# Startup of the fused attention and FFN kernel: weight and gain loads regrouped over queues and semaphores, gamma product moved, TensorE warm-up matmuls added

A Trainium2 kernel in raw Bass, reviewed for correctness before it was run.

## The reference

~~~python
import numpy as np
import jax
import jax.numpy as jnp
def _softmax(x, axis=-1):
    return jax.nn.softmax(x, axis=axis)
def _gelu(x):
    return jax.nn.gelu(x, approximate=True)
def _silu(x):
    return jax.nn.silu(x)
def _sigmoid(x):
    return jax.nn.sigmoid(x)
def _layernorm(x, axis=-1, eps=1e-05):
    m = jnp.mean(x, axis=axis, keepdims=True)
    v = jnp.var(x, axis=axis, keepdims=True)
    return (x - m) / jnp.sqrt(v + eps)
def _scatter_add(tgt, idx, src, axis=0):
    return tgt.at[idx].add(src)
def _segment_sum(src, seg, n):
    return jax.ops.segment_sum(src, seg, n)
kernel_name = 'mk_xattn_ffn_d1_seqx_r4_6fd75a'
def setup_inputs(seed: int=0):
    np.random.seed(seed)
    _w = jnp.asarray
    def _rec_inputs():
        import jax
        import jax.numpy as jnp
        _rk = jax.random.key(seed)
        x = -1.394e-06 + 0.9999 * jax.random.normal(jax.random.fold_in(_rk, 1), (1, 2048, 256), jnp.float32)
        _lenS = 2048 - jax.random.randint(jax.random.fold_in(_rk, 7), (1,), 0, max(1, 2048 // 4) + 1, jnp.int32)
        _lenS2 = 1601 - jax.random.randint(jax.random.fold_in(_rk, 8), (1,), 0, max(1, 1601 // 4) + 1, jnp.int32)
        _ctx_1024P = jax.random.normal(jax.random.fold_in(_rk, 11), (1, 16, 256), jnp.float32)
        _ctx_1024c = jax.random.dirichlet(jax.random.fold_in(_rk, 511), 0.3 * jnp.ones((16,), jnp.float32), (1, 1601))
        _ctx_1024t = jnp.einsum('bsk,bkd->bsd', _ctx_1024c, _ctx_1024P)
        _ctx_1024t = _ctx_1024t * jax.lax.rsqrt(jnp.mean(jnp.square(_ctx_1024t)) + 1e-12) * 0.953939
        ctx_1024 = -0.000392918 + 0.999932 * (_ctx_1024t + 0.3 * jax.random.normal(jax.random.fold_in(_rk, 611), (1, 1601, 256), jnp.float32))
        _validS = jnp.arange(2048)[None, :] < _lenS[:, None]
        _validS2 = jnp.arange(1601)[None, :] < _lenS2[:, None]
        _causal = jnp.tril(jnp.ones((2048, 2048), dtype=bool))
        mask_BxS2_bk0 = jnp.logical_not(jnp.broadcast_to(_validS2[:, :], (1, 1601)))
        return (x, ctx_1024, mask_BxS2_bk0)
    x, ctx_1024, mask_BxS2_bk0 = _rec_inputs()
    def _L0_xattn_setup():
        import jax, jax.numpy as jnp
        import numpy as np
        DIM = 256
        DIM_LATENT = 256
        DIM_HEAD = 64
        INNER = max(DIM, DIM_LATENT)
        HEADS = INNER // DIM_HEAD
        SCALE = DIM_HEAD ** (-0.5)
        LN_EPS = 1e-05
        RMS_EPS = 1e-08
        def layernorm(x, g, b):
            mu = jnp.mean(x, axis=-1, keepdims=True)
            var = jnp.mean(jnp.square(x - mu), axis=-1, keepdims=True)
            return (x - mu) * jax.lax.rsqrt(var + LN_EPS) * g + b
        def rmsnorm(x, gamma):
            n = jnp.linalg.norm(x, axis=-1, keepdims=True) * x.shape[-1] ** (-0.5)
            return x / jnp.maximum(n, RMS_EPS) * gamma
        key = jax.random.key(seed)
        ks = jax.random.split(key, 8)
        b, n, nl = (8, 512, 128)
        x = jax.random.normal(ks[0], (b, n, DIM), dtype=jnp.float32)
        latents = jax.random.normal(ks[1], (b, nl, DIM_LATENT), dtype=jnp.float32)
        mask = jax.random.randint(ks[2], (b, n), 0, 2).astype(bool)
        init = lambda k, shape, fan_in: jax.random.normal(k, shape, jnp.float32) * fan_in ** (-0.5)
        return {'x': x, 'latents': latents, 'mask': mask, 'ln_x_g': jnp.ones((DIM,), jnp.float32), 'ln_x_b': jnp.zeros((DIM,), jnp.float32), 'ln_l_g': jnp.ones((DIM_LATENT,), jnp.float32), 'ln_l_b': jnp.zeros((DIM_LATENT,), jnp.float32), 'q_gamma': jnp.ones((DIM_HEAD,), jnp.float32), 'k_gamma': jnp.ones((DIM_HEAD,), jnp.float32), 'W_q': init(ks[3], (DIM_LATENT, INNER), DIM_LATENT), 'W_kv': init(ks[4], (DIM, 2 * INNER), DIM), 'W_out': init(ks[5], (INNER, DIM_LATENT), INNER), 'b_out': jnp.zeros((DIM_LATENT,), jnp.float32)}
    _L0_xattn_all = _L0_xattn_setup()
    _L0_xattn_in = {k: v for k, v in _L0_xattn_all.items() if k in ('ln_x_g', 'ln_x_b', 'ln_l_g', 'ln_l_b', 'q_gamma', 'k_gamma', 'W_q', 'W_kv', 'W_out', 'b_out')}
    del _L0_xattn_all
    def _L0_ffn_setup():
        import jax, jax.numpy as jnp
        import numpy as np
        B, S, D_MODEL, D_HIDDEN = (4, 512, 256, 1024)
        def act_quant(x):
            scale = 127.0 / jnp.clip(jnp.max(jnp.abs(x), axis=-1, keepdims=True), 1e-05)
            return jnp.clip(jnp.round(x * scale), -128, 127) / scale
        def weight_quant(w):
            scale = 1.0 / jnp.clip(jnp.mean(jnp.abs(w)), 1e-05)
            return jnp.clip(jnp.round(w * scale), -1, 1) / scale
        def bit_linear(x, w):
            xq = x + jax.lax.stop_gradient(act_quant(x) - x)
            wq = w + jax.lax.stop_gradient(weight_quant(w) - w)
            return jnp.einsum('bsd,hd->bsh', xq, wq)
        def depthwise_conv1d(x_bcl, w, b):
            y = jax.lax.conv_general_dilated(x_bcl, w, window_strides=(1,), padding=[(1, 1)], dimension_numbers=('NCH', 'OIH', 'NCH'), feature_group_count=x_bcl.shape[1])
            return y + b[None, :, None]
        key = jax.random.key(seed)
        ks = jax.random.split(key, 5)
        lim1 = 1.0 / np.sqrt(D_MODEL)
        lim2 = 1.0 / np.sqrt(D_HIDDEN)
        limc = 1.0 / np.sqrt(3.0)
        return {'x': jax.random.normal(ks[0], (B, S, D_MODEL), dtype=jnp.float32), 'w1': jax.random.uniform(ks[1], (D_HIDDEN, D_MODEL), jnp.float32, -lim1, lim1), 'conv_w': jax.random.uniform(ks[2], (D_HIDDEN, 1, 3), jnp.float32, -limc, limc), 'conv_b': jax.random.uniform(ks[3], (D_HIDDEN,), jnp.float32, -limc, limc), 'w2': jax.random.uniform(ks[4], (D_MODEL, D_HIDDEN), jnp.float32, -lim2, lim2)}
    _L0_ffn_all = _L0_ffn_setup()
    _L0_ffn_in = {k: v for k, v in _L0_ffn_all.items() if k in ('w1', 'conv_w', 'conv_b', 'w2')}
    del _L0_ffn_all
    return {'x': x, 'ctx_1024': ctx_1024, 'mask_BxS2_bk0': mask_BxS2_bk0, 'L0_xattn_ln_x_g': _L0_xattn_in['ln_x_g'], 'L0_xattn_ln_x_b': _L0_xattn_in['ln_x_b'], 'L0_xattn_ln_l_g': _L0_xattn_in['ln_l_g'], 'L0_xattn_ln_l_b': _L0_xattn_in['ln_l_b'], 'L0_xattn_q_gamma': _L0_xattn_in['q_gamma'], 'L0_xattn_k_gamma': _L0_xattn_in['k_gamma'], 'L0_xattn_W_q': _L0_xattn_in['W_q'], 'L0_xattn_W_kv': _L0_xattn_in['W_kv'], 'L0_xattn_W_out': _L0_xattn_in['W_out'], 'L0_xattn_b_out': _L0_xattn_in['b_out'], 'L0_ffn_w1': _L0_ffn_in['w1'], 'L0_ffn_conv_w': _L0_ffn_in['conv_w'], 'L0_ffn_conv_b': _L0_ffn_in['conv_b'], 'L0_ffn_w2': _L0_ffn_in['w2']}
def reference(x, ctx_1024, mask_BxS2_bk0, L0_xattn_ln_x_g, L0_xattn_ln_x_b, L0_xattn_ln_l_g, L0_xattn_ln_l_b, L0_xattn_q_gamma, L0_xattn_k_gamma, L0_xattn_W_q, L0_xattn_W_kv, L0_xattn_W_out, L0_xattn_b_out, L0_ffn_w1, L0_ffn_conv_w, L0_ffn_conv_b, L0_ffn_w2):
    import jax
    import jax.numpy as jnp
    def _L0_xattn_ref(x, latents, mask, ln_x_g, ln_x_b, ln_l_g, ln_l_b, q_gamma, k_gamma, W_q, W_kv, W_out, b_out):
        import jax, jax.numpy as jnp
        import numpy as np
        DIM = 256
        DIM_LATENT = 256
        DIM_HEAD = 64
        INNER = max(DIM, DIM_LATENT)
        HEADS = INNER // DIM_HEAD
        SCALE = DIM_HEAD ** (-0.5)
        LN_EPS = 1e-05
        RMS_EPS = 1e-08
        def layernorm(x, g, b):
            mu = jnp.mean(x, axis=-1, keepdims=True)
            var = jnp.mean(jnp.square(x - mu), axis=-1, keepdims=True)
            return (x - mu) * jax.lax.rsqrt(var + LN_EPS) * g + b
        def rmsnorm(x, gamma):
            n = jnp.linalg.norm(x, axis=-1, keepdims=True) * x.shape[-1] ** (-0.5)
            return x / jnp.maximum(n, RMS_EPS) * gamma
        b, n, _ = x.shape
        nl = latents.shape[1]
        xn = layernorm(x, ln_x_g, ln_x_b)
        ln = layernorm(latents, ln_l_g, ln_l_b)
        q = ln @ W_q
        kv = jnp.concatenate([xn @ W_kv, ln @ W_kv], axis=1)
        k, v = (kv[..., :INNER], kv[..., INNER:])
        to_heads = lambda t: t.reshape(t.shape[0], t.shape[1], HEADS, DIM_HEAD).transpose(0, 2, 1, 3)
        q, k, v = (to_heads(q), to_heads(k), to_heads(v))
        qn = rmsnorm(q, q_gamma) * SCALE
        kn = rmsnorm(k, k_gamma)
        sim = jnp.einsum('bhid,bhjd->bhij', qn, kn)
        full_mask = jnp.pad(mask, ((0, 0), (0, nl)), constant_values=True)
        neg = -jnp.finfo(sim.dtype).max
        sim = jnp.where(full_mask[:, None, None, :], sim, neg)
        attn = jax.nn.softmax(sim.astype(jnp.float32), axis=-1).astype(sim.dtype)
        out = jnp.einsum('bhij,bhjd->bhid', attn, v)
        out = out.transpose(0, 2, 1, 3).reshape(b, nl, INNER)
        return out @ W_out + b_out
    def _L0_ffn_ref(x, w1, conv_w, conv_b, w2):
        import jax, jax.numpy as jnp
        import numpy as np
        B, S, D_MODEL, D_HIDDEN = (4, 512, 256, 1024)
        def act_quant(x):
            scale = 127.0 / jnp.clip(jnp.max(jnp.abs(x), axis=-1, keepdims=True), 1e-05)
            return jnp.clip(jnp.round(x * scale), -128, 127) / scale
        def weight_quant(w):
            scale = 1.0 / jnp.clip(jnp.mean(jnp.abs(w)), 1e-05)
            return jnp.clip(jnp.round(w * scale), -1, 1) / scale
        def bit_linear(x, w):
            xq = x + jax.lax.stop_gradient(act_quant(x) - x)
            wq = w + jax.lax.stop_gradient(weight_quant(w) - w)
            return jnp.einsum('bsd,hd->bsh', xq, wq)
        def depthwise_conv1d(x_bcl, w, b):
            y = jax.lax.conv_general_dilated(x_bcl, w, window_strides=(1,), padding=[(1, 1)], dimension_numbers=('NCH', 'OIH', 'NCH'), feature_group_count=x_bcl.shape[1])
            return y + b[None, :, None]
        h = bit_linear(x, w1)
        h = depthwise_conv1d(h.transpose(0, 2, 1), conv_w, conv_b)
        h = h.transpose(0, 2, 1)
        h = jax.nn.silu(h)
        return bit_linear(h, w2)
    x = x + _L0_xattn_ref(ctx_1024, _layernorm(x, axis=-1), mask_BxS2_bk0, L0_xattn_ln_x_g, L0_xattn_ln_x_b, L0_xattn_ln_l_g, L0_xattn_ln_l_b, L0_xattn_q_gamma, L0_xattn_k_gamma, L0_xattn_W_q, L0_xattn_W_kv, L0_xattn_W_out, L0_xattn_b_out)
    x = x + _L0_ffn_ref(_layernorm(x, axis=-1), L0_ffn_w1, L0_ffn_conv_w, L0_ffn_conv_b, L0_ffn_w2)
    return x
_drawn_inputs = setup_inputs
def setup_inputs(seed=0):
    import zlib
    import numpy as np
    out = dict(_drawn_inputs(seed))
    spreads = {'L0_xattn_ln_x_g': (1.0, 0.6),
     'L0_xattn_ln_x_b': (0.0, 0.411),
     'L0_xattn_ln_l_g': (1.0, 0.2),
     'L0_xattn_ln_l_b': (0.0, 0.1),
     'L0_xattn_q_gamma': (1.0, 0.6),
     'L0_xattn_k_gamma': (1.0, 0.6),
     'L0_xattn_b_out': (0.0, 0.1)}
    factors = {}
    for name, (base, spread) in spreads.items():
        noise = np.random.default_rng([zlib.crc32(name.encode()), seed]).standard_normal(out[name].shape)
        drawn = base * np.exp(spread * noise) if base else spread * noise
        out[name] = jnp.asarray(drawn.astype(out[name].dtype))
    for name, factor in factors.items():
        out[name] = (out[name] * factor).astype(out[name].dtype)
    return out
~~~

## The kernel before

This version passed the check below.

Parts that the change does not touch are left out, as marked.

~~~python
from contextlib import ExitStack
import numpy as np
import concourse.bass as bass
from concourse import mybir
ALU = mybir.AluOpType
ACT = mybir.ActivationFunctionType
AX = mybir.AxisListType
F32 = mybir.dt.float32
F16 = mybir.dt.float16
BF16 = mybir.dt.bfloat16
I32 = mybir.dt.int32
U8 = mybir.dt.uint8
P = 128
ROUND = 12582912.0
HALF_AT = 1536.0
ROUND_HALF = ROUND + float(np.array([HALF_AT], np.float16).view(np.uint16)[0])
LN_EPS = 1e-5
RMS_EPS = 1e-8
QUANT_EPS = 1e-5
MASKED = -60000.0
SAFE = 78.0
SHIFT = -4.0
SHRINK = 1.0 - 0.75 / 256.0
# ... lines 24 to 37 left out
):
    S, D = x.shape[1], x.shape[2]
    S2 = ctx_in.shape[1]
    DH = q_gamma.shape[0]
    INNER = w_q.shape[1]
    H = INNER // DH
    HID = w1.shape[0]
    T = S // P
    KD = D // P
    J = HID // P
    XP = T // 2
    CP = 2 * -(-S2 // (4 * P))
    CFULL = S2 // (2 * P)
    CREST = S2 - CFULL * 2 * P
    NT = 2 * (XP + CP)
    QUAD = 4
    HP = H // 2
    OW = DH + 1
    CHUNK = 4 * P
    NCH = S // CHUNK
    SUB = CHUNK // P
    VW = 2 * DH + 1
    BT = 2
    BC = BT * P
    NB = T // BT
    FB = 4 * P
    NF = S // FB
    FT = FB // P
# ... lines 66 to 70 left out
    with es:
        def sb(name, shape, dt):
            return es.enter_context(nc.sbuf_tensor(name, shape, dt))
        def sem(name):
            return es.enter_context(nc.semaphore(name))
        sc = [es.enter_context(nc.psum_tensor(f"sc{i}", [P, 2, 512], F32)) for i in range(2)]
        heads = es.enter_context(nc.psum_tensor("heads", [P, 2, 512], F32))
        bx = es.enter_context(nc.psum_tensor("bx", [P, 512], F32))
        by = es.enter_context(nc.psum_tensor("by", [P, 512], F32))
# ... lines 80 to 133 left out
        raw = [view(2 * 2 * INNER).rearrange("p (t g d) -> p t g d", t=2, g=2 * H) for _ in range(2)]
        sq = view(2 * 2 * INNER).rearrange("p (t g d) -> p t g d", t=2, g=2 * H)
        qkn = view(2 * 2 * INNER).rearrange("p (t g d) -> p t g d", t=2, g=2 * H)
        mu8 = view(CP * 2 * P // 4).bitcast(U8)
        at[0] = 0
# ... lines 139 to 148 left out
        dq_late = [dq16, probf[:, 2 * D:4 * D].bitcast(F16).rearrange("p (e t d) -> p e t d", e=2, t=2)]
        ot_late = [ot, probf[:, 4 * D:6 * D].rearrange("p (t k c) -> p t k c", t=2, k=KD)]
        qst = dq16[:, 0, :, 0:P]
        kqs = prob[:, 0, 0, :].bitcast(F16).rearrange("p (e c) -> p e c", e=2)
        mqs = prob[:, 0, 1, :]
        mrow = strip[:, :]
        shrow = strip[:, :].bitcast(F16).rearrange("p (h c) -> p h c", h=H)
        w1raw = xs[:, T + J:T + 2 * J, :].rearrange("p j d -> p (j d)")
        w2raw = cbuf[:, 0:KD * HID]
        wlow = [raw_.bitcast(F16) for raw_ in (w1raw, w2raw)]
        kkf = kk[:, :, :, :, :].rearrange("p g t e c -> p (g t e c)").bitcast(F32)
        vf = vs[:, :].bitcast(F32)
        ct = [f[:, n * J * FB:(n + 1) * J * FB].rearrange("p (j c) -> p j c", j=J) for f, n in ((kkf, 0), (kkf, 1), (vf, 0))]
        qf = qq[:, :, :, :].rearrange("p e g s -> p (e g s)").bitcast(F32)
        uf = [qf[:, n * HID:(n + 1) * HID] for n in range(2)]
        uq = [qf[:, 2 * HID + n * HID // 2:2 * HID + (n + 1) * HID // 2].bitcast(F16) for n in range(2)]
        ores = [cbuf[:, (2 + n) * BT * D:(3 + n) * BT * D].rearrange("p (t d) -> p t d", t=BT) for n in range(2)]
        probh = arena[:, 0:QUAD * 2 * CHUNK].bitcast(BF16).rearrange("p (k e c two) -> p k e c two", k=QUAD, e=2, two=2)[:, :, :, :, 1]
        names = """w_norm w_rest w_proj mask_in w_ffn pairs_in ident_ready consts zero_ready count_step
            count_ready scale_ready limit_ready max_ps max_step max_taken qst_ready kq_ready shift_col shift_ps
            shift_ready kb_ready col_in stats_step rstd_step rstd_ready z_ready zt_ready
            lnt_ready v_ps proj_ready raw_ready vhi_ready vlo_ready sq_ready ss_ready rms_ready qkn_ready
            qkt_ready kh_ready kl_ready qh_ready ql_ready wabs_ready wsum_ps wmean_step
            wmean_ready wround_ready wq_ready wt_ps wt_ready out_ready rec_step
            heads_done ost_ready ot_ps ot_ready y_ps xb_ready x1_ready prep_step rstd2_step
            rstd2_ready dq_ready xd_ps xd_ready h_ps edge_ps center_ready left_ready taps_done edge_step edge_done
            u_ready row_step ut_ps scale_step scale_back uscale_ready uf_ready uqt_ps uq_ready o_ps res_ready pad_done passed""".split()
        s = {n: sem(n) for n in names}
        d_x = [sem(f"x_in{i}") for i in range(XP)]
        d_c = [sem(f"c_in{i}") for i in range(CFULL + 1)]
        scores_ready = [sem(f"scores_ready{j}") for j in range(QUAD)]
        exp_done = [sem(f"exp_done{j}") for j in range(QUAD)]
        rest_ready = [sem(f"rest_ready{j}") for j in range(QUAD)]
        k_staged = [sem(f"k_staged{i}") for i in range(2)]
        q_staged = [sem(f"q_staged{i}") for i in range(HP)]
        late_step = [sem(f"late_step{i}") for i in range(2)]
        late_inverse = [sem(f"late_inverse{i}") for i in range(2)]
        late_rounded = [sem(f"late_rounded{i}") for i in range(2)]
        stored = [sem(f"stored{i}") for i in range(2)]
        block = es.enter_context(nc.Block())
        pq = bank[0].rearrange("p (t g c) -> p t g c", t=2, g=HP)
        zt = bank[1].rearrange("p (k t c) -> p k t c", k=KD, t=2)
        pqk = [[bank[2], bank[3]], [bank[6], bank[7]]]
        pv = bank[4].rearrange("p (t h d) -> p t h d", t=2, h=H)
        pk = bank[5].rearrange("p (t g c) -> p t g c", t=2, g=HP)
        hb = [bank[2], bank[3], bank[6]]
        ut = [b[:, :, :].rearrange("p b c -> p (b c)") for b in (sc[0], heads, sc[1])]
        uqt = [t[:, 0:512].bitcast(F16) for t in ut]
        ob = [bank[7][:, 0:D], bank[6][:, 0:D]]
        def edge_bank(n):
            b = bank[7][:, D:D + 2 * J] if n == 0 else bank[5][:, 0:2 * J]
            return b.rearrange("p (j e) -> p j e", e=2)
        def product_bank(n, t):
# ... lines 202 to 210 left out
        def wait(engine, name, value):
            if not isinstance(value, int) or value > 0:
                engine.wait_ge(s[name] if isinstance(name, str) else name, value)
        def quads_of(engine):
            engine.wait_ge(s["count_ready"], 1)
# ... lines 216 to 219 left out
        def projections(engine, turn, finish):
            L, C = "latent", "context"
# ... lines 222 to 225 left out
            turn(0, L, L, L, L, L, None)
            for i in range(1, XP - 4):
                turn(i, L, L, L, L, L, L)
            turn(XP - 4, C, L, L, L, L, L)
            turn(XP - 3, C, C, L, L, L, L)
            turn(XP - 2, C, C, C, L, L, L)
            turn(XP - 1, C, C, C, C, L, L)
            finish(XP - 1, L)
            nq = quads_of(engine)
            with engine.If(nq > XP // 2 + 1):
                turn(XP, C, C, C, C, C, None)
                turn(XP + 1, C, C, C, C, C, C)
                with engine.Fori(XP // 2 + 1, nq - 1) as n:
                    turn(n * 2, C, C, C, C, C, C, 0)
                    turn(n * 2 + 1, C, C, C, C, C, C, 1)
                finish(nq * 2 - 3, C)
            turn(nq * 2 - 2, None, None, None, C, C, None, 0)
            turn(nq * 2 - 1, None, None, None, None, C, C, 1)
            finish(nq * 2 - 1, C)
            return nq
        @block.sync
        def _(sp):
            sp.dma_start(xs[:, 0:2, :], xt[:, 0:2, :]).then_inc(d_x[0], 16)
            sp.dma_start(wqkv[:, :, 0:INNER], w_q.rearrange("(k p) n -> p k n", p=P)).then_inc(s["w_proj"], 16)
            sp.dma_start(wqkv[:, :, INNER:3 * INNER], w_kv.rearrange("(k p) n -> p k n", p=P)).then_inc(s["w_proj"], 16)
            for n in range(1, XP):
                sp.dma_start(xs[:, 2 * n:2 * n + 2, :], xt[:, 2 * n:2 * n + 2, :]).then_inc(d_x[n], 16)
            for n in range(CFULL):
                r0 = S2 - (n + 1) * 2 * P
                sp.dma_start(xs[:, T + 2 * n:T + 2 * n + 2, :],
                             crow[r0:r0 + 2 * P, :].rearrange("(t p) d -> p t d", p=P)).then_inc(d_c[n], 16)
            sp.wait_ge(s["zero_ready"], 1)
            for n in range(CFULL):
                sp.dma_start(mu8[64:65, n * 2 * P:(n + 1) * 2 * P], mask[:, S2 - (n + 1) * 2 * P:S2 - n * 2 * P]).then_inc(s["mask_in"], 16)
            sp.dma_start(mu8[64:65, CFULL * 2 * P:CFULL * 2 * P + CREST], mask[:, 0:CREST]).then_inc(s["mask_in"], 16)
            sp.dma_start(xs[0:CREST, T + 2 * CFULL, :], crow[0:CREST, :]).then_inc(d_c[CFULL], 16)
            sp.dma_start(wout[:, :, :], w_out.rearrange("(k p) n -> p k n", p=P)).then_inc(s["w_rest"], 16)
            with nc.allow_non_contiguous_dma(reason="a few hundred numbers, one per partition"):
                sp.dma_start(cw[:, :, :], conv_w.rearrange("(j p) a t -> p j (a t)", p=P)).then_inc(s["w_rest"], 16)
                sp.dma_start(cb[:, :], conv_b.rearrange("(j p) -> p j", p=P)).then_inc(s["w_rest"], 16)
                sp.dma_start(bout[:, :], b_out.rearrange("(a d) -> a d", a=1).to_broadcast([P, D])).then_inc(s["w_rest"], 16)
                for n in range(CFULL):
                    sp.dma_start(mcol[:, 2 * n:2 * n + 2], mask[:, S2 - (n + 1) * 2 * P:S2 - n * 2 * P].rearrange("a (t p) -> p (a t)", p=P)).then_inc(s["col_in"], 16)
                sp.dma_start(mcol[0:CREST, 2 * CFULL:2 * CFULL + 1], mask[:, 0:CREST].rearrange("a p -> p a")).then_inc(s["col_in"], 16)
            for d in d_x + d_c:
                sp.wait_ge(d, 16)
                sp.sem_inc(s["pairs_in"], 1)
            nq = quads_of(sp)
            def stage_keys(g, n, i, first=False):
                for pr in range(2):
# ... lines 276 to 279 left out
            def stage_queries(c, g):
                cols = bass.ds(c * CHUNK, CHUNK)
                sp.dma_start(qs[:, g, 0, :], qh[:, g, cols]).then_inc(q_staged[g], 16)
                sp.dma_start(qs[:, g, 1, :], ql[:, g, cols]).then_inc(q_staged[g], 16)
            sp.wait_ge(s["kl_ready"], XP)
            sp.wait_ge(s["ql_ready"], XP)
            for g in range(HP):
                stage_queries(0, g)
            stage_keys(0, 0, 0, True)
            sp.wait_ge(s["kl_ready"], nq * 2)
            sp.sem_inc(s["passed"], 1)
            sp.wait_ge(s["z_ready"], nq * 2 + 2)
            sp.sem_inc(s["passed"], 1)
            sp.dma_start(w1raw.rearrange("p (j d) -> p j d", j=J), w1.rearrange("(j p) d -> p j d", p=P)).then_inc(s["w_ffn"], 16)
            sp.dma_start(w2raw.rearrange("p (k n) -> p k n", k=KD), w2.rearrange("(k p) n -> p k n", p=P)).then_inc(s["w_ffn"], 16)
            with sp.Fori(0, NCH - 1) as c:
                for hp in range(HP):
# ... lines 297 to 315 left out
        def _(pool):
            g = nc.gpsimd
            g.memset(ident[:], 0.0).then_inc(s["ident_ready"], 1)
            pool.wait_ge(s["ident_ready"], 1)
            g.affine_select(out=ident[:], in_=ident[:], compare_op=ALU.not_equal, fill=1.0, base=0,
                            pattern=[[-1, P]], channel_multiplier=1).then_inc(s["ident_ready"], 1)
            pool.wait_ge(s["ident_ready"], 2)
            g.tensor_copy(ident16[:], ident[:]).then_inc(s["ident_ready"], 1)
            g.memset(halves[:], -0.5).then_inc(s["consts"], 1)
            g.memset(ones[:], 1.0).then_inc(s["consts"], 1)
            g.memset(one16[:], 1.0).then_inc(s["consts"], 1)
            g.memset(shifts[:, 0:1], ROUND_HALF).then_inc(s["consts"], 1)
            g.memset(shifts[:, 1:2], -HALF_AT).then_inc(s["consts"], 1)
            g.memset(shifts[:, 2:3], ROUND).then_inc(s["consts"], 1)
            pool.wait_ge(s["consts"], 6)
            def norm_scale(n, kind):
                wait(pool, "stats_step", 4 * n + 4)
# ... lines 333 to 366 left out
            def add_bias(b):
                xb = xs[:, bass.ds(b * 2, 2), :]
                g.tensor_tensor(xb, xb, bout[:, :].rearrange("p (a d) -> p a d", a=1).to_broadcast([P, 2, D]), ALU.add).then_inc(s["xb_ready"], 1)
            pool.wait_ge(s["w_rest"], 64)
            pool.wait_ge(s["z_ready"], nq * 2 + 2)
            pool.sem_inc(s["passed"], 1)
# ... lines 373 to 389 left out
        def _(dve):
            e = nc.vector
            e.memset(xs[:, T + 2 * CFULL:NT, :], 0.0)
            e.memset(mcol[:, :], 0)
            e.memset(mu8[64:65, :], 0).then_inc(s["zero_ready"], 1)
            e.memset(kb[:, 0:T], SHIFT)
            e.memset(v[:, :, :, DH:DH + 1], 1.0)
            for n in range(CP // 2):
                last = e.memset(count[64:65, 8 + n:9 + n], float(n + 1))
            last.then_inc(s["count_step"], 1)
            def count_context():
                dve.wait_ge(s["mask_in"], 16 * (CFULL + 1))
                step = Chain(dve, s["count_step"], 1)
                step(e.tensor_reduce(count[64:65, 0:CP // 2], mu8[64:65, :].rearrange("p (n r) -> p n r", n=CP // 2),
                                     AX.X, ALU.max))
                step(e.tensor_tensor(count[64:65, 0:CP // 2], count[64:65, 0:CP // 2], count[64:65, 8:8 + CP // 2], ALU.mult))
                step(e.tensor_reduce(count[64:65, 16:17], count[64:65, 0:CP // 2], AX.X, ALU.max))
                e.tensor_scalar(counti[64:65, 0:1], count[64:65, 16:17], 1.0, None, ALU.max).then_inc(s["count_ready"], 1)
            def key_bias():
                dve.wait_ge(s["col_in"], 16 * (CFULL + 1))
                e.tensor_scalar(kb[:, T:NT], mcol[:, :], -MASKED, MASKED + SHIFT, ALU.mult, ALU.add).then_inc(s["kb_ready"], 1)
            def gamma_product():
                dve.wait_ge(s["w_norm"], 16 * 10)
                step = Chain(dve, s["scale_ready"], 0)
                step(e.tensor_tensor(gq[:, 2:3], gq[:, 0:1], gq[:, 1:2], ALU.mult))
                step(e.tensor_scalar(gq[:, 3:4], gq[:, 2:3], float(DH) ** -0.5, None, ALU.mult))
                step(e.tensor_tensor(grow[64:65, 0:DH], grow[64:65, 0:DH], grow[64:65, DH:2 * DH], ALU.mult))
                step(e.tensor_reduce(grow[64:65, DH:DH + 1], grow[64:65, 0:DH], AX.X, ALU.max, apply_absolute_value=True))
                e.tensor_scalar(counti[64:65, 1:2], grow[64:65, DH:DH + 1], float(DH) ** 0.5, SAFE,
                                ALU.mult, ALU.is_gt).then_inc(s["limit_ready"], 1)
            def token_tile(n, t):
                pair = bass.ds(n & (NT // 2 - 1), 1)
                return xs[:, :, :].rearrange("p (n t) d -> p n t d", t=2)[:, pair, t, :].rearrange("p a d -> p (a d)")
            def stats(n):
                if isinstance(n, int) and n < 3:
                    dve.wait_ge(d_x[n], 16)
                elif not isinstance(n, int) and n.max_val < XP:
                    dve.wait_ge(s["pairs_in"], n + 1)
                else:
                    dve.wait_ge(s["pairs_in"], XP + CFULL + 1)
                dve.sem_inc(s["passed"], 1)
                for t in range(2):
# ... lines 432 to 443 left out
            def squares(n, g0):
# ... lines 445 to 447 left out
                e.tensor_scalar(ss[:, 0, :].rearrange("p (t g) -> p t g", t=2)[:, :, g0:],
                                ss[:, 1, :].rearrange("p (t g) -> p t g", t=2)[:, :, g0:],
                                1.0 / DH, RMS_EPS * RMS_EPS, ALU.mult, ALU.max).then_inc(s["ss_ready"], 1)
            def v_low(n):
                wait(dve, "vhi_ready", n + 1)
                slots = bass.ds(2 * n, 2)
                e.tensor_tensor(v[:, slots, :, DH + 1:VW], pv, v[:, slots, :, 0:DH], ALU.subtract).then_inc(s["vlo_ready"], 1)
            def normed_heads(n, g0, par):
                wait(dve, "rms_ready", n + 1)
                wait(dve, "qkt_ready", n)
                for t in range(2):
                    r = ss[:, 2, t * 2 * H + g0:(t + 1) * 2 * H]
                    last = e.tensor_tensor(qkn[:, t, g0:, :], raw[par][:, t, g0:, :],
                                           r.rearrange("p (g a) -> p g a", a=1).to_broadcast([P, 2 * H - g0, DH]), ALU.mult)
                last.then_inc(s["qkn_ready"], 1)
            def k_low(n):
# ... lines 464 to 466 left out
            def q_low(n):
                wait(dve, "qh_ready", n + 1)
                cols = bass.ds(n * 2 * P, 2 * P)
                for g in range(HP):
                    last = e.scalar_tensor_tensor(out=ql[:, g, cols].rearrange("p (t c) -> p t c", t=2), in0=pq[:, :, g, :], scalar=gq[:, 3:4],
                                                  in1=qh[:, g, cols].rearrange("p (t c) -> p t c", t=2), op0=ALU.mult, op1=ALU.subtract)
                last.then_inc(s["ql_ready"], 1)
            def finish(i, kind):
                k_low(i)
                if kind == "latent":
                    q_low(i)
            def turn(i, a, b, c, d, e_, f, par=None):
                par = i % 2 if par is None else par
                if a:
                    stats(i + 4)
                if f:
                    finish(i - 1, f)
                if e_:
                    normed_heads(i, 0 if e_ == "latent" else H, par)
                if d:
                    squares(i + 1, 0 if d == "latent" else H)
                if c:
                    v_low(i + 2)
                if a:
                    normed(i + 4)
                if isinstance(i, int) and i == -3:
                    gamma_product()
                if isinstance(i, int) and i == XP - 4:
                    count_context()
                if isinstance(i, int) and i == XP - 2:
                    key_bias()
            nq = projections(dve, turn, finish)
            with dve.If(unsafe(dve) > 0):
                e.memset(mrow[64:65, 0:T * P], SHIFT)
                e.tensor_scalar(mrow[64:65, T * P:NT * P], mu8[64:65, :], -MASKED, MASKED + SHIFT, ALU.mult, ALU.add)
                e.memset(y[:, 0, 0:P], 0.0).then_inc(s["max_step"], 1)
                dve.wait_ge(s["max_step"], 1)
                for hp in range(HP):
                    with dve.Fori(0, T) as t:
                        cols = bass.ds(t * P, P)
                        e.tensor_copy(qst[:, 0, :], qh[:, hp, cols])
                        e.tensor_copy(qst[:, 1, :], ql[:, hp, cols]).then_inc(s["qst_ready"], 1)
                        for eh in range(2):
                            m = (t + hp * T) * 2 + eh
                            e.memset(largest_score[:, 0:1], -3e38).then_inc(s["max_step"], 1)
                            with dve.Fori(0, nq) as i:
                                n = nq * m + i
                                dve.wait_ge(s["max_step"], n + m + 2)
# ... lines 515 to 519 left out
                                dve.wait_ge(s["max_ps"], n + 1)
                                e.tensor_reduce(largest_score[:, 1:2], bank[0], AX.X, ALU.max).then_inc(s["max_taken"], 1)
                                dve.wait_ge(s["max_taken"], n + 1)
                                e.tensor_tensor(largest_score[:, 0:1], largest_score[:, 0:1], largest_score[:, 1:2],
# ... lines 524 to 528 left out
                            e.tensor_copy(shrow[0:1, hp * 2 + eh, cols],
                                          bank[1][0:1, 0:P]).then_inc(s["shift_ready"], 1)
            def weights_summed(n):
                dve.wait_ge(s["w_ffn"], 32)
                half = (w1raw, w2raw)[n // 2][:, n % 2 * (HID * D // P // 2):(n % 2 + 1) * (HID * D // P // 2)]
                e.tensor_reduce(wsum[:, n:n + 1], half, AX.X, ALU.add, apply_absolute_value=True).then_inc(s["wabs_ready"], 1)
            def weights_clipped(w):
                src = (w1raw, w2raw)[w]
                dve.wait_ge(s["wround_ready"], 2 * w + 2)
                e.tensor_scalar(src, src, ROUND_HALF - 1.0, ROUND_HALF + 1.0, ALU.max, ALU.min).then_inc(s["wq_ready"], 1)
            def weights_mean():
# ... lines 540 to 543 left out
                e.reciprocal(wmean[:, 2:4], wmean[:, 0:2]).then_inc(s["wmean_ready"], 2)
                dve.wait_ge(s["w_rest"], 64)
                e.tensor_scalar(cw[:, :, :], cw[:, :, :], wmean[:, 0:1], None, ALU.mult)
            def remainder(n, j):
# ... lines 548 to 554 left out
            def sums_inverted(v):
                dve.wait_ge(s["out_ready"], v + 1)
                e.reciprocal(rec[:, :, :], wide[:, :, :, DH]).then_inc(s["rec_step"], 1)
            def heads_weighed(v, c, hp):
                dst = att[:, bass.ds(c * SUB, SUB), hp * 2 * DH:(hp + 1) * 2 * DH].rearrange("p s (e d) -> p e s d", e=2)
# ... lines 560 to 594 left out
            def row_largest(b):
                dve.wait_ge(s["row_step"], 7 * b + 1)
                e.tensor_reduce(fq[:, 0, 0:2], y, AX.X, ALU.max, apply_absolute_value=True).then_inc(s["row_step"], 1)
            def row_scale(b):
                dve.wait_ge(s["row_step"], 7 * b + 2)
# ... lines 600 to 698 left out
            def largest(n, t):
                m = n * FT + t
                dve.wait_ge(s["ut_ps"], m + 1)
                e.tensor_reduce(fu[:, 0, t:t + 1], ut[turned(n, t)], AX.X, ALU.max, apply_absolute_value=True).then_inc(s["scale_step"], 1)
                dve.wait_ge(s["scale_step"], 2 * m + 1)
                e.tensor_scalar(fu[:, 1, t:t + 1], fu[:, 0, t:t + 1], QUANT_EPS, 1.0 / 127.0, ALU.max, ALU.mult).then_inc(s["scale_step"], 1)
# ... lines 705 to 725 left out
            def late_largest(i):
                dve.wait_ge(late_step[i], 1)
                e.tensor_reduce(fq[:, 0, 2 * i:2 * i + 2], y_late[i], AX.X, ALU.max, apply_absolute_value=True).then_inc(late_step[i], 1)
            def late_scale(i):
                dve.wait_ge(late_step[i], 2)
# ... lines 731 to 787 left out
                    if k == FT - 1:
                        edge_taps(n, k)
                    largest(n - 1, k)
                    if 0 < k < FT - 1:
                        edge_taps(n, k)
            largest(NF - 1, 0)
            result(NF - 2, 2)
            largest(NF - 1, 1)
            result(NF - 2, 3)
            largest(NF - 1, 2)
            largest(NF - 1, 3)
            for t in range(FT):
                result(NF - 1, t)
        @block.scalar
        def _(act):
            a_ = nc.scalar
            with nc.allow_non_contiguous_dma(reason="a few hundred numbers, one per partition"):
                for i, (gain, bias) in enumerate(((ln_l_g, ln_l_b), (ln_x_g, ln_x_b))):
                    act.dma_start(lng[:, i, :, 0], gain.rearrange("(k p) -> p k", p=P)).then_inc(s["w_norm"], 16)
                    act.dma_start(lng[:, i, :, 1], bias.rearrange("(k p) -> p k", p=P)).then_inc(s["w_norm"], 16)
                for i in range(2):
                    act.dma_start(gq[i * DH:(i + 1) * DH, 0:1], q_gamma.rearrange("(d a) -> d a", a=1)).then_inc(s["w_norm"], 16)
                    act.dma_start(gq[i * DH:(i + 1) * DH, 1:2], k_gamma.rearrange("(d a) -> d a", a=1)).then_inc(s["w_norm"], 16)
            act.dma_start(grow[64:65, 0:DH], q_gamma.rearrange("(a d) -> a d", a=1)).then_inc(s["w_norm"], 16)
            act.dma_start(grow[64:65, DH:2 * DH], k_gamma.rearrange("(a d) -> a d", a=1)).then_inc(s["w_norm"], 16)
            act.wait_ge(s["consts"], 1)
            a_.activation(largest_score[:, 0:1], halves[:, 0:1], ACT.Exp)
            act.wait_ge(s["w_norm"], 16 * 10)
            def evacuate(n, g0, par):
                wait(act, "proj_ready", n + 1)
                wait(act, "qkn_ready", n - 1)
                for t in range(2):
                    last = a_.activation(raw[par][:, t, g0:, :], pqk[par][t][:, g0 * DH:].rearrange("p (g d) -> p g d", d=DH), ACT.Copy)
                last.then_inc(s["raw_ready"], 1)
            def gains(n, kind, par):
                wait(act, "zt_ready", n + 1)
                wait(act, "proj_ready", n - 1)
                for k in range(KD):
                    last = a_.activation(lnt[par][:, k, :, :], zt[:, k, :, :], ACT.Identity,
                                         scale=lng[:, kind, k, 0:1], bias=lng[:, kind, k, 1:2])
                last.then_inc(s["lnt_ready"], 1)
            def square(n, g0, par):
                wait(act, "raw_ready", n + 1)
                wait(act, "ss_ready", 2 * n)
                a_.activation(sq[:, :, g0:, :], raw[par][:, :, g0:, :], ACT.Square).then_inc(s["sq_ready"], 1)
            def k_high(n):
                wait(act, "qkt_ready", n + 1)
                a_.activation(kk[:, :, bass.ds(2 * n, 2), 0, :], pk.rearrange("p t g c -> p g t c"), ACT.Copy).then_inc(s["kh_ready"], 1)
            def v_high(n):
                wait(act, "v_ps", n + 1)
                a_.activation(v[:, bass.ds(2 * n, 2), :, 0:DH], pv, ACT.Copy).then_inc(s["vhi_ready"], 1)
            def q_high(n):
                cols = bass.ds(n * 2 * P, 2 * P)
                a_.activation(qh[:, :, cols].rearrange("p g (t c) -> p g t c", t=2), pq.rearrange("p t g c -> p g t c"),
                              ACT.Copy, scale=gq[:, 3:4]).then_inc(s["qh_ready"], 1)
            def finish(i, kind):
                k_high(i)
# ... lines 845 to 861 left out
            def weights_rounded(w, half):
                src = (w1raw, w2raw)[w][:, half * (HID * D // P // 2):(half + 1) * (HID * D // P // 2)]
                act.wait_ge(s["wmean_ready"], 2)
                a_.activation(src, src, ACT.Identity, scale=wmean[:, 2 + w:3 + w], bias=shifts[:, 0:1]).then_inc(s["wround_ready"], 1)
            def weights_t(w, half):
                act.wait_ge(s["wt_ps"], w + 1)
                dst = w1t[:, half, :] if w == 0 else w2t[:, half * 4:(half + 1) * 4, :].rearrange("p j d -> p (j d)")
                a_.activation(dst, (bx if half == 0 else by)[:, :].bitcast(F16), ACT.Identity, bias=shifts[:, 1:2]).then_inc(s["wt_ready"], 1)
            def exponential(n, i, j):
                act.wait_ge(scores_ready[j], n + 1)
                act.sem_inc(s["passed"], 1)
                a_.activation(prob[:, j, :, :], sc[j % 2][:, :, :], ACT.Exp, bias=kb[:, bass.ds(i * QUAD + j, 1)]).then_inc(exp_done[j], 1)
            def exponentials(n, i):
                for j in range(QUAD):
# ... lines 876 to 918 left out
            def center(n, j):
# ... lines 920 to 922 left out
                a_.activation(ct[n % 3][:, j, :], hb[(n * J + j) % 3], ACT.Identity, scale=cw[:, j, 1:2],
                              bias=cb[:, j:j + 1]).then_inc(s["center_ready"], 1)
            def center_ahead(n, j):
                if n + j // J < NF:
# ... lines 927 to 931 left out
            def quantize(n, t):
                m = n * FT + t
                act.wait_ge(s["uscale_ready"], m + 1)
                wait(act, "uqt_ps", m - 1)
                a_.activation(uf[t % 2], ut[turned(n, t)], ACT.Identity, scale=fu[:, 2, t:t + 1], bias=shifts[:, 0:1]).then_inc(s["uf_ready"], 1)
            def whole(n, t):
                m = n * FT + t
                act.wait_ge(s["uqt_ps"], m + 1)
                wait(act, "o_ps", m - 1)
                a_.activation(uq[t % 2], uqt[turned(n, t)], ACT.Identity, bias=shifts[:, 1:2]).then_inc(s["uq_ready"], 1)
            def late_heads_t(i):
                b = NB - 2 + i
# ... lines 944 to 987 left out
                center_ahead(n, 9)
                silu(n, 3)
                quantize(n - 1, 3)
                center_ahead(n, 10)
                whole(n - 1, 3)
            quantize(NF - 1, 0)
            whole(NF - 1, 0)
            quantize(NF - 1, 1)
            quantize(NF - 1, 2)
            whole(NF - 1, 1)
            quantize(NF - 1, 3)
            whole(NF - 1, 2)
            whole(NF - 1, 3)
        @block.tensor
        def _(pe):
            t_ = nc.tensor
            pe.wait_ge(s["ident_ready"], 3)
            pe.wait_ge(s["consts"], 6)
            pe.wait_ge(s["w_proj"], 32)
            def transpose_z(n):
                wait(pe, "z_ready", n + 1)
                wait(pe, "lnt_ready", n)
                for k in range(KD):
                    for t in range(2):
                        last = t_.transpose(zt[:, k, t, :], z[:, t, k * P:(k + 1) * P], ident[:, :])
                last.then_inc(s["zt_ready"], 1)
            def project_values(n, par):
                wait(pe, "lnt_ready", n + 1)
                wait(pe, "vlo_ready", n)
                for t in range(2):
                    for k in range(KD):
                        last = t_.matmul(pv[:, t, :, :].rearrange("p h d -> p (h d)"), lnt[par][:, k, t, :], wqkv[:, k, 2 * INNER:3 * INNER],
                                         start=(k == 0), stop=(k == KD - 1))
                last.then_inc(s["v_ps"], 1)
            def project(n, kind, par):
                wait(pe, "raw_ready", n - 1)
                c0 = 0 if kind == "latent" else INNER
                for t in range(2):
                    for k in range(KD):
                        last = t_.matmul(pqk[par][t][:, c0:2 * INNER], lnt[par][:, k, t, :], wqkv[:, k, c0:2 * INNER],
                                         start=(k == 0), stop=(k == KD - 1))
                last.then_inc(s["proj_ready"], 1)
            def transpose_qk(n, kind):
                wait(pe, "qkn_ready", n + 1)
                wait(pe, "kl_ready", n)
                if kind == "latent":
                    wait(pe, "ql_ready", n)
                for t in range(2):
                    for g in range(HP):
                        last = t_.transpose(pk[:, t, g, :], qkn[:, t, H + 2 * g:H + 2 * g + 2, :].rearrange("p e d -> p (e d)"), ident[:, :])
                    if kind == "latent":
                        for g in range(HP):
                            last = t_.transpose(pq[:, t, g, :], qkn[:, t, 2 * g:2 * g + 2, :].rearrange("p e d -> p (e d)"), ident[:, :])
                last.then_inc(s["qkt_ready"], 1)
            def turn(i, a, b, c, d, e, f, par=None):
# ... lines 1043 to 1053 left out
            def weights_total():
                pe.wait_ge(s["wabs_ready"], 4)
                t_.matmul(bx[:, 0:4], ones[:, :], wsum[:, :], start=True, stop=True).then_inc(s["wsum_ps"], 1)
            def transpose_weights(w):
                pe.wait_ge(s["wq_ready"], w + 1)
# ... lines 1059 to 1068 left out
                last.then_inc(s["wt_ps"], 1)
            pe.wait_ge(s["vlo_ready"], XP)
            pe.wait_ge(s["ql_ready"], XP)
            def all_operands():
                pe.wait_ge(s["kl_ready"], nq * 2)
# ... lines 1074 to 1077 left out
            def largest_scores():
                all_operands()
                for hp in range(HP):
                    with pe.Fori(0, T) as t:
                        pe.wait_ge(s["qst_ready"], t + hp * T + 1)
                        pe.sem_inc(s["passed"], 1)
                        for eh in range(2):
                            m = (t + hp * T) * 2 + eh
                            rows = slice(eh * DH, (eh + 1) * DH)
                            with pe.Fori(0, nq) as i:
                                pe.wait_ge(s["kq_ready"], nq * m + i + 1)
                                pe.sem_inc(s["passed"], 1)
                                for n, (q_, k_) in enumerate(((0, 0), (1, 0), (0, 1))):
                                    t_.matmul(bank[0], qst[rows, q_, :], kqs[rows, k_, :], start=(n == 0), stop=False)
                                t_.matmul(bank[0], ones[64:65, :], mqs[64:65, :], start=False, stop=True).then_inc(s["max_ps"], 1)
                            pe.wait_ge(s["shift_col"], m + 1)
                            t_.transpose(bank[1][:, 0:P], y[:, 0, 0:P], ident[:, :]).then_inc(s["shift_ps"], 1)
                pe.wait_ge(s["shift_ready"], T * H)
            def score(c, hp, n, j, shifted, begins=False):
# ... lines 1097 to 1250 left out
            def second_product(n, t):
                m = n * FT + t
                pe.wait_ge(s["uq_ready"], m + 1)
                wait(pe, "res_ready", m - (n == NF - 1 and t > 0))
                if m == 0:
                    pe.wait_ge(s["edge_step"], 1)
# ... lines 1257 to 1330 left out
_INS = ["x", "ctx_1024", "mask_BxS2_bk0", "L0_xattn_ln_x_g", "L0_xattn_ln_x_b", "L0_xattn_ln_l_g",
        "L0_xattn_ln_l_b", "L0_xattn_q_gamma", "L0_xattn_k_gamma", "L0_xattn_W_q", "L0_xattn_W_kv",
        "L0_xattn_W_out", "L0_xattn_b_out", "L0_ffn_w1", "L0_ffn_conv_w", "L0_ffn_conv_b", "L0_ffn_w2"]
def kernel(**inputs):
# ... lines 1335 to 1339 left out
    for name in _INS:
        a = np.ascontiguousarray(inputs[name])
        arrays[f"in_{name}"] = a
        args.append(nc.dram_tensor(f"in_{name}", a.shape, mybir.dt.from_np(a.dtype), kind="ExternalInput").ap())
    shape = inputs["x"].shape
    args.append(nc.dram_tensor("out_0", shape, F32, kind="ExternalOutput").ap())
# ... lines 1346 to 1349 left out
~~~

## The change

The change shortens the time before the first projection. The value weights, key and query weights, layernorm gains and q/k gammas get separate semaphores, so each consumer waits only for the bytes it reads. Loads are issued in the order of need, and the gamma loads move from the ScalarE queue to the sync queue, behind the activations. TensorE runs twelve throwaway matmuls to raise its clock while the first loads are in flight, and the gamma product moves two turns later to match its later loads.

~~~diff
--- before.py
+++ after.py
@@ -163,9 +163,9 @@
         uf = [qf[:, n * HID:(n + 1) * HID] for n in range(2)]
         uq = [qf[:, 2 * HID + n * HID // 2:2 * HID + (n + 1) * HID // 2].bitcast(F16) for n in range(2)]
         ores = [cbuf[:, (2 + n) * BT * D:(3 + n) * BT * D].rearrange("p (t d) -> p t d", t=BT) for n in range(2)]
         probh = arena[:, 0:QUAD * 2 * CHUNK].bitcast(BF16).rearrange("p (k e c two) -> p k e c two", k=QUAD, e=2, two=2)[:, :, :, :, 1]
-        names = """w_norm w_rest w_proj mask_in w_ffn pairs_in ident_ready consts zero_ready count_step
+        names = """ln_in w_norm w_rest w_values w_proj mask_in w_ffn pairs_in ident_ready consts zero_ready count_step
             count_ready scale_ready limit_ready max_ps max_step max_taken qst_ready kq_ready shift_col shift_ps
             shift_ready kb_ready col_in stats_step rstd_step rstd_ready z_ready zt_ready
             lnt_ready v_ps proj_ready raw_ready vhi_ready vlo_ready sq_ready ss_ready rms_ready qkn_ready
             qkt_ready kh_ready kl_ready qh_ready ql_ready wabs_ready wsum_ps wmean_step
@@ -245,16 +245,24 @@
             return nq
         @block.sync
         def _(sp):
             sp.dma_start(xs[:, 0:2, :], xt[:, 0:2, :]).then_inc(d_x[0], 16)
+            sp.dma_start(wqkv[:, :, 2 * INNER:3 * INNER], w_kv[:, INNER:2 * INNER].rearrange("(k p) n -> p k n", p=P)).then_inc(s["w_values"], 16)
+            sp.dma_start(xs[:, 2:4, :], xt[:, 2:4, :]).then_inc(d_x[1], 16)
+            sp.dma_start(wqkv[:, :, INNER:2 * INNER], w_kv[:, 0:INNER].rearrange("(k p) n -> p k n", p=P)).then_inc(s["w_proj"], 16)
             sp.dma_start(wqkv[:, :, 0:INNER], w_q.rearrange("(k p) n -> p k n", p=P)).then_inc(s["w_proj"], 16)
-            sp.dma_start(wqkv[:, :, INNER:3 * INNER], w_kv.rearrange("(k p) n -> p k n", p=P)).then_inc(s["w_proj"], 16)
-            for n in range(1, XP):
+            for n in range(2, XP):
                 sp.dma_start(xs[:, 2 * n:2 * n + 2, :], xt[:, 2 * n:2 * n + 2, :]).then_inc(d_x[n], 16)
             for n in range(CFULL):
                 r0 = S2 - (n + 1) * 2 * P
                 sp.dma_start(xs[:, T + 2 * n:T + 2 * n + 2, :],
                              crow[r0:r0 + 2 * P, :].rearrange("(t p) d -> p t d", p=P)).then_inc(d_c[n], 16)
+            with nc.allow_non_contiguous_dma(reason="a few hundred numbers, one per partition"):
+                for i in range(2):
+                    sp.dma_start(gq[i * DH:(i + 1) * DH, 0:1], q_gamma.rearrange("(d a) -> d a", a=1)).then_inc(s["w_norm"], 16)
+                    sp.dma_start(gq[i * DH:(i + 1) * DH, 1:2], k_gamma.rearrange("(d a) -> d a", a=1)).then_inc(s["w_norm"], 16)
+            sp.dma_start(grow[64:65, 0:DH], q_gamma.rearrange("(a d) -> a d", a=1)).then_inc(s["w_norm"], 16)
+            sp.dma_start(grow[64:65, DH:2 * DH], k_gamma.rearrange("(a d) -> a d", a=1)).then_inc(s["w_norm"], 16)
             sp.wait_ge(s["zero_ready"], 1)
             for n in range(CFULL):
                 sp.dma_start(mu8[64:65, n * 2 * P:(n + 1) * 2 * P], mask[:, S2 - (n + 1) * 2 * P:S2 - n * 2 * P]).then_inc(s["mask_in"], 16)
             sp.dma_start(mu8[64:65, CFULL * 2 * P:CFULL * 2 * P + CREST], mask[:, 0:CREST]).then_inc(s["mask_in"], 16)
@@ -408,9 +416,9 @@
             def key_bias():
                 dve.wait_ge(s["col_in"], 16 * (CFULL + 1))
                 e.tensor_scalar(kb[:, T:NT], mcol[:, :], -MASKED, MASKED + SHIFT, ALU.mult, ALU.add).then_inc(s["kb_ready"], 1)
             def gamma_product():
-                dve.wait_ge(s["w_norm"], 16 * 10)
+                dve.wait_ge(s["w_norm"], 16 * 6)
                 step = Chain(dve, s["scale_ready"], 0)
                 step(e.tensor_tensor(gq[:, 2:3], gq[:, 0:1], gq[:, 1:2], ALU.mult))
                 step(e.tensor_scalar(gq[:, 3:4], gq[:, 2:3], float(DH) ** -0.5, None, ALU.mult))
                 step(e.tensor_tensor(grow[64:65, 0:DH], grow[64:65, 0:DH], grow[64:65, DH:2 * DH], ALU.mult))
@@ -488,9 +496,9 @@
                 if c:
                     v_low(i + 2)
                 if a:
                     normed(i + 4)
-                if isinstance(i, int) and i == -3:
+                if isinstance(i, int) and i == -1:
                     gamma_product()
                 if isinstance(i, int) and i == XP - 4:
                     count_context()
                 if isinstance(i, int) and i == XP - 2:
@@ -802,18 +810,13 @@
         def _(act):
             a_ = nc.scalar
             with nc.allow_non_contiguous_dma(reason="a few hundred numbers, one per partition"):
                 for i, (gain, bias) in enumerate(((ln_l_g, ln_l_b), (ln_x_g, ln_x_b))):
-                    act.dma_start(lng[:, i, :, 0], gain.rearrange("(k p) -> p k", p=P)).then_inc(s["w_norm"], 16)
-                    act.dma_start(lng[:, i, :, 1], bias.rearrange("(k p) -> p k", p=P)).then_inc(s["w_norm"], 16)
-                for i in range(2):
-                    act.dma_start(gq[i * DH:(i + 1) * DH, 0:1], q_gamma.rearrange("(d a) -> d a", a=1)).then_inc(s["w_norm"], 16)
-                    act.dma_start(gq[i * DH:(i + 1) * DH, 1:2], k_gamma.rearrange("(d a) -> d a", a=1)).then_inc(s["w_norm"], 16)
-            act.dma_start(grow[64:65, 0:DH], q_gamma.rearrange("(a d) -> a d", a=1)).then_inc(s["w_norm"], 16)
-            act.dma_start(grow[64:65, DH:2 * DH], k_gamma.rearrange("(a d) -> a d", a=1)).then_inc(s["w_norm"], 16)
+                    act.dma_start(lng[:, i, :, 0], gain.rearrange("(k p) -> p k", p=P)).then_inc(s["ln_in"], 16)
+                    act.dma_start(lng[:, i, :, 1], bias.rearrange("(k p) -> p k", p=P)).then_inc(s["ln_in"], 16)
             act.wait_ge(s["consts"], 1)
             a_.activation(largest_score[:, 0:1], halves[:, 0:1], ACT.Exp)
-            act.wait_ge(s["w_norm"], 16 * 10)
+            act.wait_ge(s["ln_in"], 16 * 4)
             def evacuate(n, g0, par):
                 wait(act, "proj_ready", n + 1)
                 wait(act, "qkn_ready", n - 1)
                 for t in range(2):
@@ -1002,9 +1005,10 @@
         def _(pe):
             t_ = nc.tensor
             pe.wait_ge(s["ident_ready"], 3)
             pe.wait_ge(s["consts"], 6)
-            pe.wait_ge(s["w_proj"], 32)
+            for _ in range(12):
+                t_.matmul(bank[5][:, 0:P], ident[:, :], ones[:, :], start=True, stop=True)
             def transpose_z(n):
                 wait(pe, "z_ready", n + 1)
                 wait(pe, "lnt_ready", n)
                 for k in range(KD):
@@ -1012,15 +1016,19 @@
                         last = t_.transpose(zt[:, k, t, :], z[:, t, k * P:(k + 1) * P], ident[:, :])
                 last.then_inc(s["zt_ready"], 1)
             def project_values(n, par):
                 wait(pe, "lnt_ready", n + 1)
+                if isinstance(n, int) and n == 0:
+                    pe.wait_ge(s["w_values"], 16)
                 wait(pe, "vlo_ready", n)
                 for t in range(2):
                     for k in range(KD):
                         last = t_.matmul(pv[:, t, :, :].rearrange("p h d -> p (h d)"), lnt[par][:, k, t, :], wqkv[:, k, 2 * INNER:3 * INNER],
                                          start=(k == 0), stop=(k == KD - 1))
                 last.then_inc(s["v_ps"], 1)
             def project(n, kind, par):
+                if isinstance(n, int) and n == 0:
+                    pe.wait_ge(s["w_proj"], 32)
                 wait(pe, "raw_ready", n - 1)
                 c0 = 0 if kind == "latent" else INNER
                 for t in range(2):
                     for k in range(KD):
~~~

## The check

The check is the build for the chip, then a run in the instruction-level simulator with its race detector on. The run must end, and the outputs must be finite and agree with the reference within bounds. The ways it can end:

A. it passes
B. a data race: two accesses to the same memory (SBUF, PSUM or DRAM) that nothing orders, a PSUM bank conflict among them
C. a semaphore race: a wait that different increments can meet, or an increment or clear that is not ordered with a wait and can change what the wait sees
D. deadlock or hang: instructions wait on each other for ever, whether the build finds the cycle, the simulator stops, or the run times out
E. NaN or inf turns up in an output or on the way
F. wrong values: finite, but they differ from the reference by more than the check allows
G. a read of memory that was never written or still holds another tile's data, or an access out of bounds
H. the build refuses the kernel: no space, an operand or instruction that the hardware rules do not allow, or a check of the builder such as low-precision accumulation
I. the chip stops the program with an error

## The review, before the run

**Sizes.** S=2048 gives T=16 and XP=8. S2=1601 gives CP=8, CFULL=6, CREST=65 and NT=32. INNER=256 and KD=2.

**Semaphore counts.**
- `ln_in` gets four DMAs (two gains, two biases), and ScalarE waits for `16 * 4`.
- `w_norm` gets four `gq` DMAs and two `grow` DMAs, and `gamma_product` waits for `16 * 6`.
- `w_values` gets one DMA and a wait of 16. `w_proj` gets two DMAs and a wait of 32.
- Every wait equals its semaphore's full total, so partial increments from two DMAs in flight cannot meet it early. The DMA page of the Trainium skill warns of exactly that case.
- `d_x[0]` and `d_x[1]` are issued by hand and `range(2, XP)` issues the other six. All eight are covered once, and `pairs_in` still reaches 15.
- Two more semaphores bring the listed total to about 127, under the 256 on the core, of which some are reserved.

**wqkv.** Column blocks 0, 1 and 2 receive `w_q`, `w_kv[:, 0:INNER]` and `w_kv[:, INNER:2 * INNER]`. This is the same layout as the single load before.
- `project_values` reads only the third block, after `w_values`.
- `project` reads `c0:2 * INNER`, after `w_proj` reaches 32.
- Both guards need a Python `n == 0`. DVE calls `v_low(i + 2)` and `squares(i + 1)`, so value tile 0 falls in the unrolled turn -2 and projection 0 falls before turn 0. Later trips follow in TensorE program order.
- The sliced source rows are 1 KiB contiguous, so the missing non-contiguous permission does not matter.

**gq and grow.** ScalarE no longer waits for `w_norm`, yet `q_high` uses `scale=gq[:, 3:4]`. The order still holds.
- The `Chain` waits inside `gamma_product` finish that column in turn -1.
- DVE then runs `normed_heads(0)` in turn 0, which raises `qkn_ready`.
- TensorE waits for that in `transpose_qk`, and ScalarE waits for `qkt_ready` in `k_high`, which runs before `q_high`.
- `q_low` follows on DVE itself. `limit_ready` is consumed only after the projections.
- Any hidden early user of a buffer that aliases `grow` would matter now, because its load lands later. No visible line suggests one.

**Deadlock.** The gamma DMAs sit on SP before `sp.wait_ge(s["zero_ready"], 1)`, and no wait precedes them. In turn -1 DVE has already waited in `stats(3)` for all fifteen pairs, which are issued partly after the gammas. `zero_ready` comes from the first DVE memsets. No cycle appears. A hidden wait for 160 on `w_norm` would hang, but the visible users are the two that were updated.

**Warm-up matmuls.** They read `ident` after `ident_ready` 3 and `ones` after `consts` 6, so both are written.
- `ones` serves as a full stationary operand in `weights_total`, so it is 128×128. It multiplies `wsum` there and the F32 view `mqs` in `largest_scores`, so its dtype matches `ident`.
- The output `bank[5][:, 0:P]` is 512 bytes per partition, inside one bank.
- `bank[5]` is `pk`, and its first reader is `k_high` after `qkt_ready`. TensorE overwrites the region with transposes before that. No other engine touches the bank this early, so no bank collision arises.
- Twelve matmuls with `start=True` overwrite the same bytes with no semaphore between them. The TensorE page of the Trainium skill says matmuls start and complete in program order. Existing code relies on this when only the `last` matmul carries the increment.

**Numerics.** No value that reaches an output changes. The warm-up result is discarded, and `transpose` writes every column of `pk` afresh.

**Least trusted place.** The unsynchronised repeated writes to `bank[5]` deserve the least trust, if the race detector were stricter with TensorE than it is for accumulation. Next is the longer transitive path to `gq[:, 3:4]`.

Chances: A 89%, B 4%, C 1%, D 2%, E 0.5%, F 1%, G 1%, H 1%, I 0.5%.

Forecast: A

## The result

The version passed the check. It also gave the right result on a Trainium2 chip.

## Which parts matter

Each of these was run through the same check:

- the change without its part at lines 249 to 257 (from `sp.dma_start(wqkv[:, :, 0:INNER], w_q.rearrange("(k p) n -> p k n", p=`) of the kernel before: deadlocked ("DeadlockException: Deadlock detected! / simulate(): machine quiescent with 29 timeline(s) still parked — deadlock: /   core 0 I-120: parked on SemWait { wait: SyncWait { sync_type: semaphore, id: 112, ant_name: Some("count_ready"), wait_mode: sem_ge_imm, wait_value: Some(1), wait_reg: None }, receive_overhead_ns: 0 }")
- the change without its part at lines 492 to 815 (from `if isinstance(i, int) and i == -3:`) of the kernel before: failed with a semaphore race ("SemaphoreRace: DVE (I-791) waits for semaphore $101 w_norm >= 96, which can be met by Activation (I-2602) (incremented it to 16), Activation (I-2603) (incremented it to 32), Activation (I-2604) (incremented it to 48), Activation (I-2605) (incremented it to 64), Activation (I-2606) (incremented it to 80), Activation (I-2607) (incremented it to 96) and also by Activation (I-2606) (incremented it to 80), Activation (I-2607) (incremented it to 96), Activation (I-2608) (incremented it to 112), Activation (I-2609) (incremented it to 128), Activation (I-2610) (")
- the change without its part at lines 1006 to 1006 (from `pe.wait_ge(s["w_proj"], 32)`) of the kernel before: passed the check

## Why

**Counts on the split semaphores.** This is the riskiest place.
- `ln_in` has four DMAs, and ScalarE waits for `16 * 4`.
- `w_norm` has six, now issued from SP, and `gamma_product` waits for `16 * 6`.
- `w_values` has one DMA and a wait of 16. `w_proj` has two and a wait of 32.
- Each wait equals the full total, so only one set of increments can meet it.

The run without lines 492 to 815 shows the slip. ScalarE again put ten DMAs on `w_norm`, beside the six that the change issues from SP, while DVE's wait stayed at the changed value. The detector reported "DVE (I-791) waits for semaphore $101 w_norm >= 96", met by I-2602 to I-2607 and also by a later group starting at I-2606. Six of sixteen arrivals do not say which loads landed.

**The loads behind the new waits.** With lines 249 to 257 left out, SP raises neither `w_values` nor `w_norm`.
- TensorE's `pe.wait_ge(s["w_values"], 16)` in `project_values` then has no holder.
- DVE's wait in `gamma_product` has none either.
- In DVE's code order `gamma_product` (turn -1) precedes `count_context` (turn `XP - 4` = 4), which raises `count_ready`. The printed waiter I-120 is parked on `count_ready`, so it is downstream of the missing loads.
- The excerpt does not show which missing increment stopped the machine first.

**Where the gamma loads sit on SP.** They precede `sp.wait_ge(s["zero_ready"], 1)`, and no SP wait comes before them. Placed after `quads_of(sp)`, they would close a cycle. DVE would wait in turn -1 for `w_norm`, while SP would wait for the `count_ready` that DVE raises only in turn 4 (not run).

**gq on ScalarE.** ScalarE no longer waits for `w_norm`, but `q_high` reads `scale=gq[:, 3:4]`.
- DVE computes that column at the end of turn -1, then raises `qkn_ready` from `normed_heads(0)` in turn 0.
- `transpose_qk` waits for `qkn_ready`, and `k_high` waits for `qkt_ready` ahead of `q_high`.
- A product moved to the end of turn 0 would follow `normed_heads(0)`, and this path would no longer order the read (not run).
- The body of `Chain` is left out. That its steps finish before the next one starts is inferred from the dependent steps it carries.

**wqkv.** The three DMAs fill disjoint column blocks. `project_values` reads the third block after `w_values`. `project` reads the first two after `w_proj` reaches 32. The guards run only for a Python `n == 0`, and later tiles follow in TensorE's program order. TensorE's `turn` is left out, so its first calls are inferred from DVE's offsets and from the pass.

**Warm-up matmuls.** They read `ident` and `ones` after `ident_ready` 3 and `consts` 6. They write `bank[5][:, 0:P]`, the bank of `pk`, whose visible reader `k_high` waits for the transposes that overwrite it. The full version passes, so the detector accepts twelve unsynchronised TensorE writes to one place. The run without line 1006 drops the loop, restores the early `w_proj` wait and also passes, so the loop is not needed for correctness; the full version passes without the early wait.

**Not settled.** No run tested the `i == -1` placement alone, the two `n == 0` guards, or the split of `w_kv` alone. No timing is shown.

## On a chip

The result states that this version also gave the right values on a Trainium2 chip, so correctness there is not left open for that run. The gain is: the Trainium skill's TensorE page says the clock rises after about 3.4 µs of activity in a free-running window, and nothing shown measures whether twelve matmuls reach that.

## The review in hindsight

The forecast was right. The deciding step was "Every wait equals its semaphore's full total, so partial increments from two DMAs in flight cannot meet it early." The run without lines 492 to 815 confirms it, since the wait of 96 on `w_norm`, which different groups of the DMAs in flight could meet, was refused as a semaphore race.

The place it trusted least, the repeated writes to `bank[5]`, proved harmless: the check accepts them, and the version without them passes too.

One step was thinner than it sounds. The claim that "Both guards need a Python `n == 0`" and are reached that way was read from DVE's call offsets, because TensorE's `turn` is left out. The pass bears it out, but no run isolates it.

## What to carry to other kernels

When DMAs move between queues or semaphores, recount each semaphore: every DMA that raises it, on every engine, against every wait on it. A wait that different groups of the DMAs on its semaphore could meet was refused here as a semaphore race, and waits whose loads were left out ended in a deadlock reported at a semaphore further down the code. When a consumer's direct wait is dropped, write out the chain of semaphores that still orders its read.
